# A change to a kernel

A Trainium2 kernel in raw Bass. Each change is traced through the code before it is run; then its result is given, and at the end why.

## The inputs

From the reference program:

~~~python
kernel_name = 'mk_xattn_ffn_d1_seqx_r4_d0751e'
_drawn_inputs = setup_inputs
def setup_inputs(seed: int=0):
    np.random.seed(seed)
    _w = jnp.asarray
    def _rec_inputs():
        import jax
        import jax.numpy as jnp
        _rk = jax.random.key(seed)
        x = -0.000125 + 0.9999 * jax.random.normal(jax.random.fold_in(_rk, 1), (16, 256, 256), jnp.float32)
        _lenS = 256 - jax.random.randint(jax.random.fold_in(_rk, 7), (16,), 0, max(1, 256 // 4) + 1, jnp.int32)
        _lenS2 = 256 - jax.random.randint(jax.random.fold_in(_rk, 8), (16,), 0, max(1, 256 // 4) + 1, jnp.int32)
        _ctx_1024P = jax.random.normal(jax.random.fold_in(_rk, 11), (16, 16, 256), jnp.float32)
        _ctx_1024c = jax.random.dirichlet(jax.random.fold_in(_rk, 511), 0.3 * jnp.ones((16,), jnp.float32), (16, 256))
        _ctx_1024t = jnp.einsum('bsk,bkd->bsd', _ctx_1024c, _ctx_1024P)
        _ctx_1024t = _ctx_1024t * jax.lax.rsqrt(jnp.mean(jnp.square(_ctx_1024t)) + 1e-12) * 0.953939
        ctx_1024 = -1.52775e-05 + 0.999936 * (_ctx_1024t + 0.3 * jax.random.normal(jax.random.fold_in(_rk, 611), (16, 256, 256), jnp.float32))
        return (x, ctx_1024)
    x, ctx_1024 = _rec_inputs()
    def _L0_xattn_setup():
        import jax, jax.numpy as jnp
        import numpy as np
        import math
        NHEADS = 16
        CAUSAL = True
        NEG_INF = -1e+18
        key = jax.random.key(seed)
        kq, kk, kv = jax.random.split(key, 3)
        B, S, D = (4, 2048, 256)
        q = jax.random.normal(kq, (B, S, D), dtype=jnp.float32)
        k = jax.random.normal(kk, (B, S, D), dtype=jnp.float32)
        v = jax.random.normal(kv, (B, S, D), dtype=jnp.float32)
        return {'q': q, 'k': k, 'v': v}
    _L0_xattn_all = _L0_xattn_setup()
    _L0_xattn_in = {k: v for k, v in _L0_xattn_all.items() if k in ()}
    del _L0_xattn_all
    def _L0_ffn_setup():
        import jax, jax.numpy as jnp
        import numpy as np
        B, S, D, H, E = (4, 512, 256, 1024, 8)
        key = jax.random.key(seed)
        ks = jax.random.split(key, 8)
        s_d = 1.0 / np.sqrt(D)
        s_h = 1.0 / np.sqrt(H)
        return {'x': jax.random.normal(ks[0], (B, S, D), dtype=jnp.float32), 'gate_w': jax.random.uniform(ks[1], (E, D), jnp.float32, -s_d, s_d), 'gate_b': jax.random.uniform(ks[2], (E,), jnp.float32, -s_d, s_d), 'w1': jax.random.uniform(ks[3], (E, H, D), jnp.float32, -s_d, s_d), 'b1': jax.random.uniform(ks[4], (E, H), jnp.float32, -s_d, s_d), 'w2': jax.random.uniform(ks[5], (E, D, H), jnp.float32, -s_h, s_h), 'b2': jax.random.uniform(ks[6], (E, D), jnp.float32, -s_h, s_h)}
    _L0_ffn_all = _L0_ffn_setup()
    _L0_ffn_in = {k: v for k, v in _L0_ffn_all.items() if k in ('gate_w', 'gate_b', 'w1', 'b1', 'w2', 'b2')}
    del _L0_ffn_all
    return {'x': x, 'ctx_1024': ctx_1024, 'L0_ffn_gate_w': _L0_ffn_in['gate_w'], 'L0_ffn_gate_b': _L0_ffn_in['gate_b'], 'L0_ffn_w1': _L0_ffn_in['w1'], 'L0_ffn_b1': _L0_ffn_in['b1'], 'L0_ffn_w2': _L0_ffn_in['w2'], 'L0_ffn_b2': _L0_ffn_in['b2']}
def setup_inputs(seed=0):
    import zlib
    import numpy as np
    out = dict(_drawn_inputs(seed))
    spreads = {}
    factors = {'L0_ffn_b1': 5.159, 'L0_ffn_b2': 4.053}
    for name, (base, spread) in spreads.items():
        noise = np.random.default_rng([zlib.crc32(name.encode()), seed]).standard_normal(out[name].shape)
        drawn = base * np.exp(spread * noise) if base else spread * noise
        out[name] = jnp.asarray(drawn.astype(out[name].dtype))
    for name, factor in factors.items():
        out[name] = (out[name] * factor).astype(out[name].dtype)
    return out
~~~

## The kernel

This version passes the check below. Parts that the changes do not touch are left out, as marked.

~~~python
from contextlib import ExitStack
import numpy as np
import concourse.bass as bass
from concourse import mybir
F32 = mybir.dt.float32
F16 = mybir.dt.float16
BF16 = mybir.dt.bfloat16
I32 = mybir.dt.int32
ALU = mybir.AluOpType
ACT = mybir.ActivationFunctionType
AX_X = mybir.AxisListType.X
P = 128
HEADS = 16
EPS = 1e-5
MASKED = -4e18
W1_SCALE = 64.0
W2_SCALE = 128.0
G = 2
SKIPPED_ROW = 1 << 20
class Mark:
    def __init__(self, sem, value, at):
        self.sem, self.value, self.at = sem, value, at
class Queue:
    def __init__(self, sem):
        self.sem, self.steps, self.count, self.free = sem, [], 0, 0.0
    def run(self, engine):
        waited = {}
        for marks, issue, sem, inc in self.steps:
            for m in marks:
                if waited.get(m.sem, 0) < m.value:
                    engine.wait_ge(m.sem, m.value)
                    waited[m.sem] = m.value
            issue(engine).then_inc(sem, inc)
class Op:
    def __init__(self, queue, waits, issue, us, name=None, dma=None, kbytes=0):
        self.queue, self.waits, self.issue, self.us, self.name = queue, waits, issue, us, name
        self.dma, self.kbytes = dma, kbytes
class Order:
    WAKE = 0.13
    def __init__(self):
        self.marks, self.dma_free = {}, 0.0
    def start(self, op):
        at = op.queue.free
        for w in op.waits:
            if w is None:
                continue
# ... lines 47 to 53 left out
        return at
    def commit(self, op, at):
        marks = [w if isinstance(w, Mark) else self.marks[w] for w in op.waits
                 if w is not None and (isinstance(w, Mark) or w[1] >= 0)]
        q = op.queue
        q.free = at + op.us
# ... lines 60 to 71 left out
    def merge(self, lanes):
        wanted = [next(lane, None) for lane in lanes]
        while any(wanted):
            ready = [(self.start(op), n) for n, op in enumerate(wanted) if op is not None]
            ready = [r for r in ready if r[0] is not None]
            if not ready:
                raise RuntimeError(f"every lane waits: {[(n, o.name, o.waits) for n, o in enumerate(wanted) if o]}")
            at, n = min(ready)
            m = self.commit(wanted[n], at)
# ... lines 81 to 84 left out
def xattn_moe_kernel(nc, x, ctx_in, gate_w, gate_b, w1, b1, w2, b2, out):
    T, D = x.shape
    E = gate_b.shape[1]
    H = w1.shape[2] * P // D
    HD = D // HEADS
    KD, KH = D // P, H // P
    NT = T // P
    NG = NT // G
    BANDS = HEADS // 2
    NTILES = NT + E - 1
    STRIDE = T + 2 * P
    ROW = D + 4
    HALF = 512
    SCALE = 1.0 / float(np.sqrt(HD))
    WC = H
    CHUNKS = 2 * E * KD * H // WC
    assert KD * H == KH * D
    dve_us = lambda n: 0.065 + n / 960
    act_us = lambda n: 0.21 + n / 1200
    pool_us = lambda n: 0.1 + n * 0.0021
    pe_us = lambda n: max(n, 64) / 2400 + 0.003
    pe32_us = lambda n: max(0.213, 4 * n / 2400)
    def band_size(b):
        return 2 * G * (2 * b + 2) * HD
    sorted_rows = nc.dram_tensor("sorted_rows", [E * STRIDE, ROW], F32).ap()
    bias_rows = nc.dram_tensor("bias_rows", [E, 3, H + D], BF16).ap()
    stack = ExitStack()
    with stack:
        def sb(name, shape, dt=F32):
            return stack.enter_context(nc.sbuf_tensor(name, shape, dt))
        def ps(name):
            return stack.enter_context(nc.psum_tensor(name, [P, HALF], F32))
        def sem(name):
            return stack.enter_context(nc.semaphore(name))
        ident = sb("ident", [P, P])
        before = sb("before", [P, P], BF16)
        ones_bf = sb("ones_bf", [P, P], BF16)
        ones_row = sb("ones_row", [1, P])
        minus_half = sb("minus_half", [P, G])
        first_wins = sb("first_wins", [P, G, E])
        region = sb("region", [P, G, E])
        gate_sb = sb("gate_sb", [P, KD, E])
        gate_b_sb = sb("gate_b_sb", [1, E])
        w1_hi, w1_lo, w2_hi, w2_lo = [sb(n, [P, E * KD * H], F16) for n in ("w1_hi", "w1_lo", "w2_hi", "w2_lo")]
        XR = 4
        x_sb = sb("x_sb", [P, XR, G * D])
        c_sb = sb("c_sb", [P, 2, G * D])
        vt_sb = sb("vt_sb", [P, 2, G * D])
        q_sb = sb("q_sb", [P, G * D])
        a_sb = sb("a_sb", [P, 2, G * D])
        s_sb = sb("s_sb", [P, G * D])
        d_sb = sb("d_sb", [P, G * D])
        o_sb = sb("o_sb", [P, G * D])
        POOL_BANDS = {"qk": (7, 6), "pv": (7, 6)}
        DVE_BANDS = {k: tuple(b for b in reversed(range(BANDS)) if b not in v) for k, v in POOL_BANDS.items()}
        PR = 2
        prod = sb("prod", [P, PR, max(band_size(b) for v in DVE_BANDS.values() for b in v)])
        pprod_at, n = {}, 0
        for kind, bands in POOL_BANDS.items():
            for b in bands:
                pprod_at[kind, b] = n
                n += band_size(b)
        pprod = sb("pprod", [P, n])
        passed = sb("passed", [P, G, D], BF16)
        xstat = sb("xstat", [P, 2, 4, G])
        rowmax = sb("rowmax", [P, 2, HEADS * G])
        rowsum = sb("rowsum", [P, 2, HEADS * G])
        pay = sb("pay", [P, 2, G, ROW])
        stat1 = sb("stat1", [P, 2, 4, G])
# ... lines 154 to 156 left out
        onehot = sb("onehot", [P, NT, E], BF16)
        seen = sb("seen", [P, NT + 1, E], BF16)
        slot_f = sb("slot_f", [P, G])
        slot_i = sb("slot_i", [P, 2, G], I32)
        used = sb("used", [1, E])
# ... lines 162 to 166 left out
        FR = 4
        rows = sb("rows", [P, FR, ROW])
        brow = sb("brow", [3, 2, H + D], BF16)
        xn2 = sb("xn2", [P, D])
        xt_hi = sb("xt_hi", [P, D], F16)
        xt_lo = sb("xt_lo", [P, D], F16)
        h_parts = sb("h_parts", [P, 2 * 2 * H], F16)
        h_hi = [h_parts[:, n * 2 * H:n * 2 * H + H] for n in range(2)]
        h_lo = [h_parts[:, n * 2 * H + H:(n + 1) * 2 * H] for n in range(2)]
        w_in = [h_parts[:, n * 2 * WC:(n + 1) * 2 * WC].bitcast(F32) for n in range(2)]
        q_ps, a_ps, r_ps, m_ps, h0_ps, h1_ps, y_bank = [ps(n) for n in
            ("q_ps", "a_ps", "r_ps", "m_ps", "h0_ps", "h1_ps", "y_ps")]
        h_ps = (h0_ps, h1_ps)
        xt2_ps, y_ps = m_ps[:, 0:D], y_bank[:, 0:D]
        LG = r_ps[:, 0:G * E]
        RK = r_ps[:, G * E:2 * G * E]
        CN = r_ps[:, 2 * G * E:2 * G * E + E]
        pe, act, dve, pool, sp = [Queue(sem(n)) for n in ("s_pe", "s_act", "s_dve", "s_pool", "s_sp")]
        s_x = [sem(f"s_x{n}") for n in range(XR)]
        s_c = [sem(f"s_c{n}") for n in range(2)]
        s_w = [sem(f"s_w{n}") for n in range(2)]
# ... lines 188 to 194 left out
        KB_GROUP = P * G * D * 4 / 1024
        def load_x():
            for i in range(NG):
                r = i % XR
                yield Op(sp, [("x1", i - XR)], lambda e, i=i, r=r: e.dma_start(x_sb[:, r, :], x_v[i]),
                         0.5, ("x", i), (s_x[r], 16 * (i // XR + 1)), KB_GROUP)
        def load_context():
            for i in range(NG):
                c = i % 2
                yield Op(sp, [("qk", i - 2), ("qk_pool", i - 2), ("vt", i - 2)],
                         lambda e, i=i, c=c: e.dma_start(c_sb[:, c, :], c_v[i]),
                         0.5, ("c", i), (s_c[c], 16 * (i // 2 + 1)), KB_GROUP)
        def weights():
            def load(n):
                src = (w1, w2)[n % 2].rearrange("p e w -> p (e w)")[:, n // 2 * WC:(n // 2 + 1) * WC]
                return Op(sp, [("weight_lo", n - 2)], lambda e: e.dma_start(w_in[n % 2], src),
                          0.5, ("weight_in", n), (s_w[n % 2], 16 * (n // 2 + 1)), P * WC * 4 / 1024)
            yield load(0)
            yield load(1)
            for n in range(CHUNKS):
                cols = slice(n // 2 * WC, (n // 2 + 1) * WC)
                hi, lo, scale = ((w1_hi, w1_lo, W1_SCALE), (w2_hi, w2_lo, W2_SCALE))[n % 2]
                k = yield Op(act, [("weight_in", n)], lambda e, n=n, hi=hi, cols=cols, scale=scale: e.activation(
                    hi[:, cols], w_in[n % 2], ACT.Copy, scale=scale), act_us(WC))
                yield Op(dve, [k], lambda e, n=n, hi=hi, lo=lo, cols=cols, scale=scale: e.scalar_tensor_tensor(
                    out=lo[:, cols], in0=w_in[n % 2], scalar=scale, in1=hi[:, cols], op0=ALU.mult, op1=ALU.subtract),
                    dve_us(WC), ("weight_lo", n))
                if n + 2 < CHUNKS:
                    yield load(n + 2)
            M["weights", 0] = M["weight_lo", CHUNKS - 1]
        def small_constants():
            k = yield Op(pool, [], lambda e: e.memset(ident[:], 1.0), 0.2)
            yield Op(pool, [k], lambda e: e.affine_select(
                out=ident[:], in_=ident[:], compare_op=ALU.is_equal, fill=0.0, base=0,
                pattern=[[-1, P]], channel_multiplier=1), 0.25, ("ident", 0))
            k = yield Op(pool, [], lambda e: e.memset(ones_bf[:], 1.0), 0.2)
            yield Op(pool, [k], lambda e: e.affine_select(
                out=before[:], in_=ones_bf[:], compare_op=ALU.is_gt, fill=0.0, base=0,
                pattern=[[1, P]], channel_multiplier=-1), 0.25, ("before", 0))
            yield Op(pool, [], lambda e: e.memset(minus_half[:], -0.5), 0.1, ("minus_half", 0))
            yield Op(dve, [], lambda e: e.memset(s_sb[:], MASKED), 0.6, ("masked", 0))
            yield Op(dve, [], lambda e: e.memset(seen[:, 0, :], 0.0), 0.1)
            yield Op(dve, [], lambda e: e.memset(ones_row[:], 1.0), 0.1)
            for n in range(E):
                yield Op(dve, [], lambda e, n=n: e.memset(first_wins[:, :, n], float(E - n)), 0.1)
                yield Op(dve, [], lambda e, n=n: e.memset(region[:, :, n], float(n * STRIDE)), 0.1)
                yield Op(dve, [], lambda e, n=n: e.memset(used[:, n:n + 1], float(E - 1 - n) / E), 0.1, ("tables", 0))
        bias_wide = pprod[0:E, 0:H + D]
        bias_parts = pprod[0:E, H + D:H + D + 3 * (H + D) // 2].bitcast(BF16).rearrange("p (n w) -> p n w", n=3)
        def small_inputs():
            yield Op(sp, [], lambda e: e.dma_start(bias_wide[:, 0:H], b1), 0.5, None, (s_bias_in, 32), 32)
            k = yield Op(sp, [], lambda e: e.dma_start(bias_wide[:, H:], b2), 0.5, None, (s_bias_in, 32), 8)
            yield Op(sp, [], lambda e: e.dma_start(gate_sb[:], gate_w), 0.5, None, (s_gate, 32), 8)
            yield Op(sp, [], lambda e: e.dma_start(gate_b_sb[:], gate_b), 0.5, ("gate", 0), (s_gate, 32), 1)
            us = dve_us(H)
            k = yield Op(dve, [k], lambda e: e.tensor_scalar(
                bias_wide[:, 0:H], bias_wide[:, 0:H], W1_SCALE, None, ALU.mult), us)
            k = yield Op(dve, [k], lambda e: e.tensor_scalar(
                bias_wide[:, H:], bias_wide[:, H:], W1_SCALE * W2_SCALE, None, ALU.mult), us)
            for n in range(3):
                k = yield Op(dve, [k], lambda e, n=n: e.tensor_copy(bias_parts[:, n, :], bias_wide), us)
                if n < 2:
                    k = yield Op(dve, [k], lambda e, n=n: e.tensor_tensor(
                        bias_wide, bias_wide, bias_parts[:, n, :], ALU.subtract), us)
            for n in range(3):
                yield Op(sp, [k], lambda e, n=n: e.dma_start(bias_rows[:, n, :], bias_parts[:, n, :]),
                         0.5, ("bias_rows", 0), (s_bias_out, 48), 8)
        def ln_stats(src, st, passed, waits):
            for g in range(G):
                k = yield Op(act, waits, lambda e, g=g: e.activation(
                    passed(g), src(g), ACT.Identity, accum_out=st[:, 0, g:g + 1]), act_us(D) + 0.09)
            k = yield Op(pool, [k], lambda e: e.tensor_scalar(
# ... lines 267 to 274 left out
        def x_stats():
            for i in range(NG):
                st = xstat[:, i % 2]
                x_g = lambda g, i=i: x_sb[:, i % XR, g * D:(g + 1) * D]
                k = yield from ln_stats(x_g, st, lambda g: passed[:, g],
                                        [("x", i), ("q_psum", i - 2), ("q", i - 2), ("q_shift", i - 1)])
                k = yield Op(pool, [k, ("minus_half", 0)], lambda e, st=st: e.tensor_tensor(
                    st[:, 2, :], st[:, 1, :], minus_half[:], ALU.pow), 0.63)
                yield Op(pool, [k], lambda e, st=st: e.tensor_tensor(
                    st[:, 3, :], st[:, 0, :], st[:, 2, :], ALU.mult), 0.15, ("q_shift", i))
        def queries(dst, name, frees):
            for i in range(NG):
                st = xstat[:, i % 2]
                for g in range(G):
                    o = dst.rearrange("p (h g d) -> p g h d", h=HEADS, g=G)[:, g]
                    s = x_sb[:, i % XR, g * D:(g + 1) * D].rearrange("p (h d) -> p h d", h=HEADS)
                    yield Op(act, [("q_shift", i)] + frees(i), lambda e, g=g, o=o, s=s, st=st: e.activation(
                        o, s, ACT.Identity, scale=st[:, 2, g:g + 1], bias=st[:, 3, g:g + 1]),
                        act_us(D) + 0.1, (name, i) if g == G - 1 else None)
        def turned_values():
            for i in range(NG):
                v = c_sb[:, i % 2, :].rearrange("p (g k d) -> p g d k", g=G, k=HEADS)
                o = vt_sb[:, i % 2, :].rearrange("p (g d k) -> p g d k", g=G, k=HEADS)
                for g in range(G):
                    yield Op(act, [("c", i), ("pv", i - 2), ("pv_pool", i - 2)],
                             lambda e, g=g, o=o, v=v: e.copy(o[:, g], v[:, g]), act_us(D),
                             ("vt", i) if g == G - 1 else None)
        def qk_operands(b, q, c):
            K = 2 * b + 2
            q_ = q[:, 2 * b * G * HD:(2 * b + 2) * G * HD].rearrange("p (qg d) -> p qg d", d=HD)
            c_ = c.rearrange("p (g k d) -> p g (k d)", g=G, k=HEADS)[:, :, 0:K * HD]
            return (q_.unsqueeze(2).to_broadcast([P, 2 * G, K, HD]),
                    c_.unsqueeze(1).to_broadcast([P, 2, G, K * HD]))
        def pv_operands(b, a, v):
            K = 2 * b + 2
            a_ = a[:, 2 * b * G * HEADS:(2 * b + 2) * G * HEADS].rearrange("p (qg k) -> p qg k", k=HEADS)[:, :, 0:K]
            v_ = v.rearrange("p (gd k) -> p gd k", k=HEADS)[:, :, 0:K]
            return (a_.unsqueeze(2).to_broadcast([P, 2 * G, HD, K]),
                    v_.unsqueeze(1).to_broadcast([P, 2, G * HD, K]))
        def product(queue, kind, i, b, dst, waits, name):
            n, K = band_size(b), 2 * b + 2
            on_pool = queue is pool
            if kind == "qk":
                in0, in1 = qk_operands(b, (q_sb if on_pool else q_ps)[:], c_sb[:, i % 2, :])
                o = dst[:, 0:n].rearrange("p (qg k d) -> p qg k d", qg=2 * G, k=K)
            else:
                in0, in1 = pv_operands(b, a_sb[:, i % 2, :] if on_pool else a_ps[:], vt_sb[:, i % 2, :])
                o = dst[:, 0:n].rearrange("p (qg d k) -> p qg d k", qg=2 * G, k=K)
            return Op(queue, waits, lambda e: e.tensor_tensor(o, in0, in1, ALU.mult),
                      (pool_us if on_pool else dve_us)(n), name)
        def band_sum(kind, i, b, src, waits, name):
            n, K = band_size(b), 2 * b + 2
            if kind == "qk":
                o = s_sb[:, 2 * b * G * HEADS:(2 * b + 2) * G * HEADS] \
                    .rearrange("p (qg k) -> p qg k", k=HEADS)[:, :, 0:K]
                v = src[:, 0:n].rearrange("p (qg k d) -> p qg k d", k=K, d=HD)
            else:
                o = o_sb[:, 2 * b * G * HD:(2 * b + 2) * G * HD]
                v = src[:, 0:n].rearrange("p (qgd k) -> p qgd k", k=K)
            return Op(dve, waits, lambda e: e.tensor_reduce(o, v, AX_X, ALU.add), dve_us(n), name)
        def pool_products():
            def one(kind, i):
                ready = [("q", i), ("c", i)] if kind == "qk" else [("a", i), ("vt", i)]
                for b in POOL_BANDS[kind]:
                    yield product(pool, kind, i, b, pprod[:, pprod_at[kind, b]:],
                                  ready + [(kind + "_sum", i - 1, b), ("bias_rows", 0)], (kind + "_product", i, b))
                M[kind + "_pool", i] = M[kind + "_product", i, POOL_BANDS[kind][-1]]
            yield from one("qk", 0)
            for i in range(NG):
                if i + 1 < NG:
                    yield from one("qk", i + 1)
                yield from one("pv", i)
        prod_free = [None] * PR
        prod_next = [0]
        def vector_bands(kind, i):
            if kind == "qk":
                ready, free = [("q_psum", i), ("c", i)], [("minus_max", i - 1), ("masked", 0)]
            else:
                ready, free = [("a_psum", i), ("vt", i)], [("attended", i - 1)]
            behind = None
            own = DVE_BANDS[kind]
            for n, b in enumerate(own):
                r = prod_next[0] % PR
                prod_next[0] += 1
                k = yield product(dve, kind, i, b, prod[:, r, :], ready + [prod_free[r]],
                                  (kind, i) if n == len(own) - 1 else None)
                if behind:
                    pb, pr, pk = behind
                    prod_free[pr] = yield band_sum(kind, i, pb, prod[:, pr, :], [pk] + free, (kind + "_sum", i, pb))
                behind = (b, r, k)
            for n, b in enumerate(POOL_BANDS[kind]):
                yield band_sum(kind, i, b, pprod[:, pprod_at[kind, b]:], [(kind + "_product", i, b)] + free,
                               (kind + "_sum", i, b))
                if n == 0:
                    pb, pr, pk = behind
                    prod_free[pr] = yield band_sum(kind, i, pb, prod[:, pr, :], [pk] + free, (kind + "_sum", i, pb))
        def attention():
            for i in range(NG + 1):
                if i < NG:
                    yield from vector_bands("qk", i)
                    sums = [("qk_sum", i, b) for b in range(BANDS)]
                    s = s_sb[:]
                    corner = bass.AP(tensor=s.tensor, offset=s.offset + 1, ap=[
                        list(s.ap[0]), [2 * G * HEADS + 2, BANDS], [HEADS, G]])
                    k = yield Op(dve, sums, lambda e, corner=corner: e.memset(corner, MASKED), 0.08)
                    yield Op(dve, [k, ("minus_max", i - 2)], lambda e, i=i: e.tensor_reduce(
                        rowmax[:, i % 2, :], s_sb[:].rearrange("p (qg k) -> p qg k", k=HEADS), AX_X, ALU.max),
                        dve_us(G * D), ("max", i))
                if i > 0:
                    j = i - 1
                    yield Op(dve, [("a", j), ("attended", j - 2)], lambda e, j=j: e.tensor_reduce(
                        rowsum[:, j % 2, :], a_sb[:, j % 2, :].rearrange("p (qg k) -> p qg k", k=HEADS),
                        AX_X, ALU.add), dve_us(G * D), ("sum", j))
                    yield from vector_bands("pv", j)
                    yield Op(dve, [("sum", j)], lambda e, j=j: e.reciprocal(
                        rowsum[:, j % 2, :], rowsum[:, j % 2, :]), 0.27, ("inverse", j))
        def softmax():
            for i in range(NG):
                st = s_sb[:].rearrange("p (qg k) -> p qg k", k=HEADS)
                mx = rowmax[:, i % 2, :].unsqueeze(2).to_broadcast([P, HEADS * G, HEADS])
                dt = d_sb[:].rearrange("p (qg k) -> p qg k", k=HEADS)
                yield Op(pool, [("max", i), ("a", i - 1), ("a_psum", i - 1)],
                         lambda e, st=st, mx=mx, dt=dt: e.tensor_tensor(dt, st, mx, ALU.subtract),
                         pool_us(G * D), ("minus_max", i))
                yield Op(act, [("minus_max", i), ("pv_pool", i - 2), ("sum", i - 2)],
                         lambda e, i=i: e.activation(a_sb[:, i % 2, :], d_sb[:], ACT.Exp, scale=SCALE),
                         act_us(G * D), ("a", i))
                yield Op(act, [("minus_max", i), ("pv", i - 1)],
                         lambda e: e.activation(a_ps[:], d_sb[:], ACT.Exp, scale=SCALE),
                         act_us(G * D), ("a_psum", i))
        def residual(i):
            r = i % 2
            o = o_sb[:].rearrange("p (qg d) -> p qg d", d=HD)
            inv = rowsum[:, r, :].unsqueeze(2).to_broadcast([P, HEADS * G, HD])
            k = yield Op(pool, [("inverse", i)] + [("pv_sum", i, b) for b in range(BANDS)],
                         lambda e: e.tensor_tensor(o, o, inv, ALU.mult), pool_us(G * D))
            for g in range(G):
                xo = x_sb[:, i % XR, g * D:(g + 1) * D].rearrange("p (q d) -> p q d", q=HEADS)
                oo = o_sb[:].rearrange("p (q g d) -> p g q d", q=HEADS, g=G)[:, g]
                po = pay[:, r, g, 0:D].rearrange("p (q d) -> p q d", q=HEADS)
                yield Op(pool, [k, ("scatter", i - 2), ("q", i), ("q_psum", i)],
                         lambda e, xo=xo, oo=oo, po=po: e.tensor_tensor(po, xo, oo, ALU.add),
                         pool_us(D), ("x1", i) if g == G - 1 else None)
            M["attended", i] = M["x1", i]
        def row_tails(i):
            r = i % 2
            yield Op(pool, [("scatter", i - 2)], lambda e: e.iota(
                pay[:, r, :, :].bitcast(I32)[:, :, D + 2], pattern=[[1, G]], base=i * P * G, channel_multiplier=G),
                0.08, ("ids", i))
            yield Op(pool, [("scatter", i - 2)], lambda e: e.memset(pay[:, r, :, D + 3], 0.0), 0.04, ("pad", i))
# ... lines 425 to 449 left out
        def choose(i):
# ... lines 451 to 453 left out
            oh = onehot[:, i * G:(i + 1) * G, :]
            k = yield Op(dve, [("logits", i)], lambda e: e.tensor_reduce(top[:, 0, :], lg, AX_X, ALU.max), 0.08)
            k = yield Op(dve, [k], lambda e: e.tensor_tensor(v[0], lg, bc(0), ALU.is_ge), 0.08)
            k = yield Op(dve, [k, ("tables", 0)], lambda e: e.tensor_tensor(v[1], v[0], first_wins[:], ALU.mult), 0.08)
            k = yield Op(dve, [k], lambda e: e.tensor_reduce(top[:, 1, :], v[1], AX_X, ALU.max), 0.08)
            k = yield Op(dve, [k], lambda e: e.tensor_tensor(oh, v[1], bc(1), ALU.is_equal), 0.08, ("hot", i))
            for n in range(i * G, (i + 1) * G):
                k = yield Op(dve, [k], lambda e, n=n: e.tensor_tensor(
                    seen[:, n + 1, :], seen[:, n, :], onehot[:, n, :], ALU.add), 0.08, ("seen", i))
        def rank(i):
            for g in range(G):
                n = i * G + g
                o = RK[:, g * E:(g + 1) * E]
                yield Op(pe, [("hot", i), ("before", 0)], lambda e, n=n, o=o: e.matmul(
                    o, before[:], onehot[:, n, :], start=True, stop=False), 0.06)
                yield Op(pe, [("seen", i)], lambda e, n=n, o=o: e.matmul(
                    o, ones_bf[:], seen[:, n, :], start=False, stop=True), 0.06)
            yield Op(pe, [], lambda e: e.matmul(CN, ones_bf[:], seen[:, (i + 1) * G, :], start=True, stop=True),
                     0.06, ("ranked", i))
# ... lines 473 to 489 left out
        def picks_after(i):
            n = (i + 1) * G * P - E * (P - 1)
            return NTILES if i == NG - 1 else max(0, (n - 1) // P + 1)
# ... lines 493 to 512 left out
        def fill():
            filler = prod[:, 0, 0:2 * ROW].rearrange("p (r c) -> p r c", r=2)
            k = yield Op(dve, [("ranked", NG - 1)], lambda e: e.tensor_copy(count_i[:], CN[0:1, :]), 0.08)
            k2 = yield Op(pool, [("pv_sum", NG - 1, b) for b in range(BANDS)],
                          lambda e: e.memset(filler, 0.0), 0.6)
            k2 = yield Op(pool, [k2], lambda e: e.memset(filler.bitcast(I32)[:, :, D + 2], SKIPPED_ROW), 0.1)
            for n in range(E):
                def issue(eng, n=n):
                    count = eng.value_load(count_i[0:1, n:n + 1], min_val=0, max_val=T)
                    row = nc.snap(count + n * STRIDE, min_val=0, max_val=E * STRIDE - 2 * P)
                    return eng.dma_start(
                        sorted_rows[bass.ds(row, 2 * P), :].rearrange("(p r) c -> p r c", r=2), filler)
                yield Op(sp, [k, k2], issue, 0.6, ("filled", 0), (s_fill, 16 * E), 260)
        def routing():
            for i in range(NG):
                yield from residual(i)
                yield from row_tails(i)
                yield from gate(i)
                yield from choose(i)
                yield from rank(i)
                yield from scatter(i)
                for j in range(picks_after(i - 1) if i else 0, picks_after(i)):
                    yield from pick(j, i)
            yield from fill()
        def fetch():
            for j in range(NTILES):
                r, i = j % FR, group_of[j]
                waits = [("plan", j), ("scatter", i), ("scatter", i - 1), ("stored", j - FR)]
                if i == NG - 1:
                    waits.append(("filled", 0))
                def issue_rows(eng, j=j, r=r):
                    u = eng.value_load(plan[0:1, j:j + 1], min_val=0, max_val=E * (T + P))
                    row = nc.snap((u & (E - 1)) * STRIDE + (u >> (E.bit_length() - 1)),
                                  min_val=0, max_val=E * STRIDE - P)
                    return eng.dma_start(rows[:, r, :], sorted_rows[bass.ds(row, P), :])
                def issue_bias(eng, j=j, r=r):
                    u = eng.value_load(plan[0:1, j:j + 1], min_val=0, max_val=E * (T + P))
                    e_ = nc.snap(u & (E - 1), min_val=0, max_val=E - 1)
                    return eng.dma_start(brow[:, j % 2, :].unsqueeze(1), bias_rows[bass.ds(e_, 1), :, :]
                                         .rearrange("e n w -> n e w"))
                yield Op(sp, waits, issue_rows, 0.7, ("rows", j), (s_rows[r], 16 * (j // FR + 1)), 130)
                yield Op(sp, [("plan", j), ("bias_rows", 0), ("down", j - 2)], issue_bias, 0.6,
                         ("brow", j), (s_brow[j % 2], 16 * (j // 2 + 1)), 8)
# ... lines 556 to 570 left out
            def first(eng):
                u = eng.value_load(plan[0:1, j:j + 1], min_val=0, max_val=E * (T + P))
                weights_at[j] = nc.snap((u & (E - 1)) * (KD * H), min_val=0, max_val=(E - 1) * KD * H)
                return eng.matmul(h_ps[0][:, 0:P], brow[:, j % 2, 0:P], ones_bf[0:3, :], start=True, stop=False)
# ... lines 575 to 591 left out
        def down(j):
            yield Op(pe, [("y", j - 1), ("h_lo", j, 0)], lambda e: e.matmul(
                y_ps, ones_bf[0:3, :], brow[:, j % 2, H:H + D], start=True, stop=False), pe_us(D))
            for n in range(KH):
                for h, w in ((h_hi, w2_hi), (h_hi, w2_lo), (h_lo, w2_hi)):
                    last = n == KH - 1 and h is h_lo
                    yield Op(pe, [("h_lo", j, n * P // HALF)], lambda e, n=n, h=h, w=w, last=last: e.matmul(
                        y_ps, h[j % 2][:, n * P:(n + 1) * P], w[:, bass.ds(weights_at[j] + n * D, D)],
                        start=False, stop=last), pe_us(D), ("down", j) if last else None)
        def ups():
            for j in range(NTILES):
                yield from up(j)
        def downs():
            for j in range(NTILES):
                yield from down(j)
        def relus():
            for j in range(NTILES):
                for c in range(H // HALF):
                    cols = slice(c * HALF, (c + 1) * HALF)
                    k = yield Op(act, [("up_part", j, c), ("down", j - 2), ("weights", 0)],
                                 lambda e, j=j, c=c, cols=cols: e.activation(h_hi[j % 2][:, cols], h_ps[c][:], ACT.Relu),
                                 act_us(HALF))
                    yield Op(dve, [k, ("down", j - 2)], lambda e, j=j, c=c, cols=cols: e.scalar_tensor_tensor(
                        out=h_lo[j % 2][:, cols], in0=h_ps[c][:], scalar=0.0, in1=h_hi[j % 2][:, cols],
                        op0=ALU.max, op1=ALU.subtract), dve_us(HALF), ("h_lo", j, c))
        def results():
            for j in range(NTILES):
                r = j % FR
                k = yield Op(dve, [("down", j)], lambda e, r=r: e.scalar_tensor_tensor(
                    out=rows[:, r, 0:D], in0=y_ps, scalar=1.0 / (W1_SCALE * W2_SCALE), in1=rows[:, r, 0:D],
                    op0=ALU.mult, op1=ALU.add), dve_us(D), ("y", j))
                yield Op(pool, [k], lambda e, r=r: e.indirect_dma_start(
                    out=out, out_offset=bass.IndirectOffsetOnAxis(
                        ap=rows[:, r, :].bitcast(I32)[:, D + 2:D + 3], axis=0),
                    in_=rows[:, r, 0:D], in_offset=None, bounds_check=T - 1, oob_is_err=False),
                    1.04, ("stored", j), (s_out[r], 16 * (j // FR + 1)), 128)
        order = Order()
        M = order.marks
        order.merge([
            load_x(), load_context(), small_constants(), small_inputs(), routing(), fetch(), results(),
            expert_inputs(), relus(),
            downs(), ups(), softmax(), x_stats(),
            queries(q_ps[:], "q_psum", lambda i: [("qk", i - 1)]),
            queries(q_sb[:], "q", lambda i: [("qk_pool", i - 1)]),
            turned_values(), pool_products(), attention(), weights(),
        ])
        block = stack.enter_context(nc.Block())
        @block.sync
        def _(eng):
            sp.run(eng)
            for r in range(FR):
                eng.wait_ge(s_out[r], 16 * ((NTILES - r + FR - 1) // FR))
        @block.scalar
        def _(eng):
            act.run(eng)
        @block.vector
        def _(eng):
            dve.run(eng)
        @block.gpsimd
        def _(eng):
            pool.run(eng)
        @block.tensor
        def _(eng):
            pe.run(eng)
def kernel(x, ctx_1024, L0_ffn_gate_w, L0_ffn_gate_b, L0_ffn_w1, L0_ffn_b1, L0_ffn_w2, L0_ffn_b2):
    import concourse.bacc as bacc
    from concourse.bass_utils import run_bass_kernel_spmd
    B, S, D = x.shape
    E, H, _ = L0_ffn_w1.shape
# ... lines 661 to 672 left out
    args = [nc.dram_tensor(n, a.shape, mybir.dt.from_np(a.dtype), kind="ExternalInput").ap() for n, a in arrays.items()]
    res = nc.dram_tensor("result", (B * S, D), F32, kind="ExternalOutput").ap()
# ... lines 675 to 678 left out
~~~

## The check

Each version is built for the chip and then run in the instruction-level simulator with its race detector on. The run must end, and the outputs must be finite and agree with the reference within bounds. A version can fail by a data race, a semaphore race, a deadlock, NaN or inf, wrong values, a read of memory that it has not written, or a refusal by the build. The simulator fills memory that was never written with NaN and refuses most reads of bytes that still belong to an earlier tile.

## Change 1, to the kernel above

~~~diff
--- before.py
+++ after.py
@@ -13,8 +13,7 @@
 HEADS = 16
 EPS = 1e-5
 MASKED = -4e18
-W1_SCALE = 64.0
-W2_SCALE = 128.0
+W_SCALE = 64.0
 G = 2
 SKIPPED_ROW = 1 << 20
 class Mark:
@@ -117,6 +116,8 @@
         def sem(name):
             return stack.enter_context(nc.semaphore(name))
         ident = sb("ident", [P, P])
+        scaled_ident = sb("scaled_ident", [P, P])
+        minus_ident = sb("minus_ident", [P, P], F16)
         before = sb("before", [P, P], BF16)
         ones_bf = sb("ones_bf", [P, P], BF16)
         ones_row = sb("ones_row", [1, P])
@@ -126,7 +127,7 @@
         gate_sb = sb("gate_sb", [P, KD, E])
         gate_b_sb = sb("gate_b_sb", [1, E])
         w1_hi, w1_lo, w2_hi, w2_lo = [sb(n, [P, E * KD * H], F16) for n in ("w1_hi", "w1_lo", "w2_hi", "w2_lo")]
-        XR = 4
+        XR = 3
         x_sb = sb("x_sb", [P, XR, G * D])
         c_sb = sb("c_sb", [P, 2, G * D])
         vt_sb = sb("vt_sb", [P, 2, G * D])
@@ -135,16 +136,13 @@
         s_sb = sb("s_sb", [P, G * D])
         d_sb = sb("d_sb", [P, G * D])
         o_sb = sb("o_sb", [P, G * D])
-        POOL_BANDS = {"qk": (7, 6), "pv": (7, 6)}
-        DVE_BANDS = {k: tuple(b for b in reversed(range(BANDS)) if b not in v) for k, v in POOL_BANDS.items()}
+        DVE_BANDS = tuple(reversed(range(BANDS - 2)))
+        TOP = 4
+        TQ = HEADS - TOP
+        TC = TOP * G * HEADS
         PR = 2
-        prod = sb("prod", [P, PR, max(band_size(b) for v in DVE_BANDS.values() for b in v)])
-        pprod_at, n = {}, 0
-        for kind, bands in POOL_BANDS.items():
-            for b in bands:
-                pprod_at[kind, b] = n
-                n += band_size(b)
-        pprod = sb("pprod", [P, n])
+        prod = sb("prod", [P, PR, band_size(DVE_BANDS[0])])
+        pprod = sb("pprod", [P, 2, TC * HD])
         passed = sb("passed", [P, G, D], BF16)
         xstat = sb("xstat", [P, 2, 4, G])
         rowmax = sb("rowmax", [P, 2, HEADS * G])
@@ -174,8 +172,8 @@
         h_hi = [h_parts[:, n * 2 * H:n * 2 * H + H] for n in range(2)]
         h_lo = [h_parts[:, n * 2 * H + H:(n + 1) * 2 * H] for n in range(2)]
         w_in = [h_parts[:, n * 2 * WC:(n + 1) * 2 * WC].bitcast(F32) for n in range(2)]
-        q_ps, a_ps, r_ps, m_ps, h0_ps, h1_ps, y_bank = [ps(n) for n in
-            ("q_ps", "a_ps", "r_ps", "m_ps", "h0_ps", "h1_ps", "y_ps")]
+        q_ps, a_ps, r_ps, m_ps, h0_ps, h1_ps, y_bank, top_ps = [ps(n) for n in
+            ("q_ps", "a_ps", "r_ps", "m_ps", "h0_ps", "h1_ps", "y_ps", "top_ps")]
         h_ps = (h0_ps, h1_ps)
         xt2_ps, y_ps = m_ps[:, 0:D], y_bank[:, 0:D]
         LG = r_ps[:, 0:G * E]
@@ -207,26 +205,37 @@
         def weights():
             def load(n):
                 src = (w1, w2)[n % 2].rearrange("p e w -> p (e w)")[:, n // 2 * WC:(n // 2 + 1) * WC]
-                return Op(sp, [("weight_lo", n - 2)], lambda e: e.dma_start(w_in[n % 2], src),
+                return Op(sp, [("weight_lo", n - 2, WC // HALF - 1)], lambda e: e.dma_start(w_in[n % 2], src),
                           0.5, ("weight_in", n), (s_w[n % 2], 16 * (n // 2 + 1)), P * WC * 4 / 1024)
             yield load(0)
             yield load(1)
             for n in range(CHUNKS):
-                cols = slice(n // 2 * WC, (n // 2 + 1) * WC)
-                hi, lo, scale = ((w1_hi, w1_lo, W1_SCALE), (w2_hi, w2_lo, W2_SCALE))[n % 2]
-                k = yield Op(act, [("weight_in", n)], lambda e, n=n, hi=hi, cols=cols, scale=scale: e.activation(
-                    hi[:, cols], w_in[n % 2], ACT.Copy, scale=scale), act_us(WC))
-                yield Op(dve, [k], lambda e, n=n, hi=hi, lo=lo, cols=cols, scale=scale: e.scalar_tensor_tensor(
-                    out=lo[:, cols], in0=w_in[n % 2], scalar=scale, in1=hi[:, cols], op0=ALU.mult, op1=ALU.subtract),
-                    dve_us(WC), ("weight_lo", n))
+                at = n // 2 * WC
+                hi, lo = ((w1_hi, w1_lo), (w2_hi, w2_lo))[n % 2]
+                high = yield Op(act, [("weight_in", n)], lambda e, n=n, hi=hi, at=at: e.activation(
+                    hi[:, at:at + WC], w_in[n % 2], ACT.Copy, scale=W_SCALE), act_us(WC))
+                for c in range(WC // HALF):
+                    cols = slice(at + c * HALF, at + (c + 1) * HALF)
+                    yield Op(pe, [("weight_in", n), ("weight_lo", n - 1, c), ("scaled_ident", 0)],
+                             lambda e, n=n, c=c: e.matmul(
+                                 h_ps[c][:], scaled_ident[:], w_in[n % 2][:, c * HALF:(c + 1) * HALF],
+                                 start=True, stop=False), pe32_us(HALF))
+                    k = yield Op(pe, [high, ("minus_ident", 0)], lambda e, c=c, hi=hi, cols=cols: e.matmul(
+                        h_ps[c][:], minus_ident[:], hi[:, cols], start=False, stop=True), pe_us(HALF))
+                    yield Op(act, [k], lambda e, c=c, lo=lo, cols=cols: e.copy(lo[:, cols], h_ps[c][:]),
+                             act_us(HALF), ("weight_lo", n, c))
                 if n + 2 < CHUNKS:
                     yield load(n + 2)
-            M["weights", 0] = M["weight_lo", CHUNKS - 1]
+            M["weights", 0] = M["weight_lo", CHUNKS - 1, WC // HALF - 1]
         def small_constants():
             k = yield Op(pool, [], lambda e: e.memset(ident[:], 1.0), 0.2)
             yield Op(pool, [k], lambda e: e.affine_select(
                 out=ident[:], in_=ident[:], compare_op=ALU.is_equal, fill=0.0, base=0,
                 pattern=[[-1, P]], channel_multiplier=1), 0.25, ("ident", 0))
+            yield Op(pool, [("ident", 0)], lambda e: e.tensor_scalar(
+                scaled_ident[:], ident[:], W_SCALE, 0.0, ALU.mult, ALU.add), 0.25, ("scaled_ident", 0))
+            yield Op(pool, [("ident", 0)], lambda e: e.tensor_scalar(
+                minus_ident[:], ident[:], -1.0, 0.0, ALU.mult, ALU.add), 0.25, ("minus_ident", 0))
             k = yield Op(pool, [], lambda e: e.memset(ones_bf[:], 1.0), 0.2)
             yield Op(pool, [k], lambda e: e.affine_select(
                 out=before[:], in_=ones_bf[:], compare_op=ALU.is_gt, fill=0.0, base=0,
@@ -239,8 +248,8 @@
                 yield Op(dve, [], lambda e, n=n: e.memset(first_wins[:, :, n], float(E - n)), 0.1)
                 yield Op(dve, [], lambda e, n=n: e.memset(region[:, :, n], float(n * STRIDE)), 0.1)
                 yield Op(dve, [], lambda e, n=n: e.memset(used[:, n:n + 1], float(E - 1 - n) / E), 0.1, ("tables", 0))
-        bias_wide = pprod[0:E, 0:H + D]
-        bias_parts = pprod[0:E, H + D:H + D + 3 * (H + D) // 2].bitcast(BF16).rearrange("p (n w) -> p n w", n=3)
+        bias_wide = pprod[0:E, 0, 0:H + D]
+        bias_parts = pprod[0:E, 1, 0:3 * (H + D) // 2].bitcast(BF16).rearrange("p (n w) -> p n w", n=3)
         def small_inputs():
             yield Op(sp, [], lambda e: e.dma_start(bias_wide[:, 0:H], b1), 0.5, None, (s_bias_in, 32), 32)
             k = yield Op(sp, [], lambda e: e.dma_start(bias_wide[:, H:], b2), 0.5, None, (s_bias_in, 32), 8)
@@ -248,9 +257,9 @@
             yield Op(sp, [], lambda e: e.dma_start(gate_b_sb[:], gate_b), 0.5, ("gate", 0), (s_gate, 32), 1)
             us = dve_us(H)
             k = yield Op(dve, [k], lambda e: e.tensor_scalar(
-                bias_wide[:, 0:H], bias_wide[:, 0:H], W1_SCALE, None, ALU.mult), us)
+                bias_wide[:, 0:H], bias_wide[:, 0:H], W_SCALE, None, ALU.mult), us)
             k = yield Op(dve, [k], lambda e: e.tensor_scalar(
-                bias_wide[:, H:], bias_wide[:, H:], W1_SCALE * W2_SCALE, None, ALU.mult), us)
+                bias_wide[:, H:], bias_wide[:, H:], W_SCALE * W_SCALE, None, ALU.mult), us)
             for n in range(3):
                 k = yield Op(dve, [k], lambda e, n=n: e.tensor_copy(bias_parts[:, n, :], bias_wide), us)
                 if n < 2:
@@ -311,17 +320,15 @@
             v_ = v.rearrange("p (gd k) -> p gd k", k=HEADS)[:, :, 0:K]
             return (a_.unsqueeze(2).to_broadcast([P, 2 * G, HD, K]),
                     v_.unsqueeze(1).to_broadcast([P, 2, G * HD, K]))
-        def product(queue, kind, i, b, dst, waits, name):
+        def product(kind, i, b, dst, waits, name):
             n, K = band_size(b), 2 * b + 2
-            on_pool = queue is pool
             if kind == "qk":
-                in0, in1 = qk_operands(b, (q_sb if on_pool else q_ps)[:], c_sb[:, i % 2, :])
+                in0, in1 = qk_operands(b, q_ps[:], c_sb[:, i % 2, :])
                 o = dst[:, 0:n].rearrange("p (qg k d) -> p qg k d", qg=2 * G, k=K)
             else:
-                in0, in1 = pv_operands(b, a_sb[:, i % 2, :] if on_pool else a_ps[:], vt_sb[:, i % 2, :])
+                in0, in1 = pv_operands(b, a_ps[:], vt_sb[:, i % 2, :])
                 o = dst[:, 0:n].rearrange("p (qg d k) -> p qg d k", qg=2 * G, k=K)
-            return Op(queue, waits, lambda e: e.tensor_tensor(o, in0, in1, ALU.mult),
-                      (pool_us if on_pool else dve_us)(n), name)
+            return Op(dve, waits, lambda e: e.tensor_tensor(o, in0, in1, ALU.mult), dve_us(n), name)
         def band_sum(kind, i, b, src, waits, name):
             n, K = band_size(b), 2 * b + 2
             if kind == "qk":
@@ -332,18 +339,42 @@
                 o = o_sb[:, 2 * b * G * HD:(2 * b + 2) * G * HD]
                 v = src[:, 0:n].rearrange("p (qgd k) -> p qgd k", k=K)
             return Op(dve, waits, lambda e: e.tensor_reduce(o, v, AX_X, ALU.add), dve_us(n), name)
-        def pool_products():
+        def top_products():
             def one(kind, i):
-                ready = [("q", i), ("c", i)] if kind == "qk" else [("a", i), ("vt", i)]
-                for b in POOL_BANDS[kind]:
-                    yield product(pool, kind, i, b, pprod[:, pprod_at[kind, b]:],
-                                  ready + [(kind + "_sum", i - 1, b), ("bias_rows", 0)], (kind + "_product", i, b))
-                M[kind + "_pool", i] = M[kind + "_product", i, POOL_BANDS[kind][-1]]
-            yield from one("qk", 0)
+                if kind == "qk":
+                    ready, dst = [("q", i), ("c", i), ("bias_rows", 0)], pprod[:, 0, :]
+                    fixed = q_sb[:, TQ * G * HD:].rearrange("p (q g d) -> p q g d", q=TOP, g=G)
+                    moving = c_sb[:, i % 2, :].rearrange("p (g kd) -> p g kd", g=G)
+                else:
+                    ready, dst = [("a", i), ("vt", i), ("bias_rows", 0)], pprod[:, 1, :]
+                    fixed = a_sb[:, i % 2, TQ * G * HEADS:].rearrange("p (q g k) -> p q g k", q=TOP, g=G)
+                    moving = vt_sb[:, i % 2, :].rearrange("p (g dk) -> p g dk", g=G)
+                o = dst.rearrange("p (qg m n) -> p qg m n", qg=TOP * G, m=HEADS)
+                fixed = fixed.rearrange("p q g n -> p (q g) n").unsqueeze(2).to_broadcast([P, TOP * G, HEADS, HD])
+                moving = moving.unsqueeze(1).to_broadcast([P, TOP, G, HEADS * HD])
+                return Op(pool, ready + [(kind + "_top_added", i - 1)],
+                          lambda e: e.tensor_tensor(o, fixed, moving, ALU.mult), pool_us(TC * HD), (kind + "_pool", i))
+            yield one("qk", 0)
             for i in range(NG):
                 if i + 1 < NG:
-                    yield from one("qk", i + 1)
-                yield from one("pv", i)
+                    yield one("qk", i + 1)
+                yield one("pv", i)
+        def top_sums():
+            def one(kind, i, bank_read):
+                src = pprod[:, ("qk", "pv").index(kind), :].rearrange("p (c n) -> p c n", n=HD)
+                acc = top_ps[:, ("qk", "pv").index(kind) * TC:][:, 0:TC]
+                for n in range(HD):
+                    yield Op(pe, [(kind + "_pool", i), bank_read, ("ident", 0)],
+                             lambda e, n=n: e.matmul(acc, ident[:], src[:, :, n], start=n == 0, stop=n == HD - 1),
+                             pe32_us(TC), (kind + "_top_added", i))
+                free, dst = [(("minus_max", i - 1), s_sb), (("attended", i - 1), o_sb)][kind == "pv"]
+                return (yield Op(act, [(kind + "_top_added", i), free, ("masked", 0)],
+                                 lambda e: e.copy(dst[:, TQ * G * HEADS:], acc), act_us(TC), (kind + "_top", i)))
+            k = yield from one("qk", 0, None)
+            for i in range(NG):
+                if i + 1 < NG:
+                    k = yield from one("qk", i + 1, k)
+                k = yield from one("pv", i, k)
         prod_free = [None] * PR
         prod_next = [0]
         def vector_bands(kind, i):
@@ -352,31 +383,29 @@
             else:
                 ready, free = [("a_psum", i), ("vt", i)], [("attended", i - 1)]
             behind = None
-            own = DVE_BANDS[kind]
-            for n, b in enumerate(own):
-                r = prod_next[0] % PR
-                prod_next[0] += 1
-                k = yield product(dve, kind, i, b, prod[:, r, :], ready + [prod_free[r]],
-                                  (kind, i) if n == len(own) - 1 else None)
+            for b in DVE_BANDS + (None,):
+                if b is not None:
+                    r = prod_next[0] % PR
+                    prod_next[0] += 1
+                    k = yield product(kind, i, b, prod[:, r, :], ready + [prod_free[r]],
+                                      (kind, i) if b == DVE_BANDS[-1] else None)
                 if behind:
                     pb, pr, pk = behind
                     prod_free[pr] = yield band_sum(kind, i, pb, prod[:, pr, :], [pk] + free, (kind + "_sum", i, pb))
                 behind = (b, r, k)
-            for n, b in enumerate(POOL_BANDS[kind]):
-                yield band_sum(kind, i, b, pprod[:, pprod_at[kind, b]:], [(kind + "_product", i, b)] + free,
-                               (kind + "_sum", i, b))
-                if n == 0:
-                    pb, pr, pk = behind
-                    prod_free[pr] = yield band_sum(kind, i, pb, prod[:, pr, :], [pk] + free, (kind + "_sum", i, pb))
         def attention():
             for i in range(NG + 1):
                 if i < NG:
                     yield from vector_bands("qk", i)
-                    sums = [("qk_sum", i, b) for b in range(BANDS)]
+                    sums = [("qk_sum", i, b) for b in DVE_BANDS] + [("qk_top", i)]
                     s = s_sb[:]
                     corner = bass.AP(tensor=s.tensor, offset=s.offset + 1, ap=[
                         list(s.ap[0]), [2 * G * HEADS + 2, BANDS], [HEADS, G]])
                     k = yield Op(dve, sums, lambda e, corner=corner: e.memset(corner, MASKED), 0.08)
+                    for q in range(TQ, HEADS - 2, 2):
+                        late = s[:, q * G * HEADS:(q + 2) * G * HEADS] \
+                            .rearrange("p (qg k) -> p qg k", k=HEADS)[:, :, q + 2:]
+                        k = yield Op(dve, [("qk_top", i)], lambda e, late=late: e.memset(late, MASKED), 0.08)
                     yield Op(dve, [k, ("minus_max", i - 2)], lambda e, i=i: e.tensor_reduce(
                         rowmax[:, i % 2, :], s_sb[:].rearrange("p (qg k) -> p qg k", k=HEADS), AX_X, ALU.max),
                         dve_us(G * D), ("max", i))
@@ -406,7 +435,7 @@
             r = i % 2
             o = o_sb[:].rearrange("p (qg d) -> p qg d", d=HD)
             inv = rowsum[:, r, :].unsqueeze(2).to_broadcast([P, HEADS * G, HD])
-            k = yield Op(pool, [("inverse", i)] + [("pv_sum", i, b) for b in range(BANDS)],
+            k = yield Op(pool, [("inverse", i), ("pv_top", i)] + [("pv_sum", i, b) for b in DVE_BANDS],
                          lambda e: e.tensor_tensor(o, o, inv, ALU.mult), pool_us(G * D))
             for g in range(G):
                 xo = x_sb[:, i % XR, g * D:(g + 1) * D].rearrange("p (q d) -> p q d", q=HEADS)
@@ -513,7 +542,7 @@
         def fill():
             filler = prod[:, 0, 0:2 * ROW].rearrange("p (r c) -> p r c", r=2)
             k = yield Op(dve, [("ranked", NG - 1)], lambda e: e.tensor_copy(count_i[:], CN[0:1, :]), 0.08)
-            k2 = yield Op(pool, [("pv_sum", NG - 1, b) for b in range(BANDS)],
+            k2 = yield Op(pool, [("pv_sum", NG - 1, b) for b in DVE_BANDS],
                           lambda e: e.memset(filler, 0.0), 0.6)
             k2 = yield Op(pool, [k2], lambda e: e.memset(filler.bitcast(I32)[:, :, D + 2], SKIPPED_ROW), 0.1)
             for n in range(E):
@@ -618,7 +647,7 @@
             for j in range(NTILES):
                 r = j % FR
                 k = yield Op(dve, [("down", j)], lambda e, r=r: e.scalar_tensor_tensor(
-                    out=rows[:, r, 0:D], in0=y_ps, scalar=1.0 / (W1_SCALE * W2_SCALE), in1=rows[:, r, 0:D],
+                    out=rows[:, r, 0:D], in0=y_ps, scalar=1.0 / (W_SCALE * W_SCALE), in1=rows[:, r, 0:D],
                     op0=ALU.mult, op1=ALU.add), dve_us(D), ("y", j))
                 yield Op(pool, [k], lambda e, r=r: e.indirect_dma_start(
                     out=out, out_offset=bass.IndirectOffsetOnAxis(
@@ -633,7 +662,7 @@
             downs(), ups(), softmax(), x_stats(),
             queries(q_ps[:], "q_psum", lambda i: [("qk", i - 1)]),
             queries(q_sb[:], "q", lambda i: [("qk_pool", i - 1)]),
-            turned_values(), pool_products(), attention(), weights(),
+            turned_values(), top_products(), top_sums(), attention(), weights(),
         ])
         block = stack.enter_context(nc.Block())
         @block.sync
~~~

### Trace

1. Hunks in order.
- `W1_SCALE`, `W2_SCALE` become `W_SCALE = 64.0`.
- New SBUF tensors `scaled_ident` (F32) and `minus_ident` (F16).
- `XR` goes 4 to 3: `x_sb` slots and `s_x` semaphores.
- `POOL_BANDS` goes; `DVE_BANDS` = 5..0, `TOP`=4, `TQ`=12, `TC`=128; `pprod` is resized.
- An eighth PSUM tensor, `top_ps`.
- `weights()`: the low part comes from two matmuls into `h_ps[c]` and an ACT copy, replacing a DVE op.
- Two Pool `tensor_scalar` ops make the identities.
- `bias_parts` moves within `pprod`; the second bias's scale changes.
- `product` is DVE only; `top_products` (Pool) and `top_sums` (PE, ACT) are new.
- `vector_bands` loses the Pool band sums; `attention` gains `late` memsets.
- `residual`, `fill`, `results` and the lane list follow.

2. Scales. Could one place keep the old factor? Weights carry 64 each, the first bias 64, the second 64*64, and `results` divides by `W_SCALE * W_SCALE`. A w2 element is at most 1/32, so 64x gives 2; its F16 residue is near 1e-3 with subnormal steps of 6e-8. The two parts keep about fp32 accuracy. The scales agree.

3. Space. SBUF per partition: +512 and +256 for the identities, -2048 for `x_sb`. `pprod` was 2*(1024+896)*4 = 15360 and is now 2*2048*4 = 16384, +1024. Net -256 bytes. PSUM: eight [P,512] F32 tensors, 2 KiB each, fill exactly the eight banks that the Trainium skill (PSUM page) gives. `prod` rows stay at `band_size(5)` = 768, above the filler's 520.

4. `XR = 3`. Load i waits `("x1", i - 3)`. x1(i) itself waits `("q", i)` and `("q_psum", i)`, so every printed reader of the slot is behind it. Does the shorter ring make a cycle? Pool order is qk(i+1), then pv(i). x(i+1) needs x1(i-2), which needs pv(i-2), and that is two products earlier. For i=3: slot 0, value 16*2, wait x1(0). No cycle closes.

5. Weights. CHUNKS = 32, and `WC // HALF` = 2. For n=0 the wait `("weight_lo", -1, c)` has a negative index and is skipped. ACT writes `hi`; PE computes 64*w with an F32 pair, then adds -hi with an F16 pair, `start=False, stop=True`, waiting on `high` and `minus_ident`. ACT copies to `lo`. For n=1, c=0 PE waits for `("weight_lo", 0, 0)`, so the bank has been read. Load n+2 waits for `("weight_lo", n, 1)`, which is behind both fp32 reads of `w_in[n % 2]` and behind the earlier ACT read. F32 and F16 are mixed only between instructions, never within one. n=31 sets `M["weights", 0]` to the last copy. PE wrote the residue on full 128-row regions, so no stale bit matters.

6. `h_ps` is now shared by `weights` and `up`. Could `up(0)` put its `start=True` bias matmul on `h_ps[0]` between the two weight matmuls? `relus` waits `("weights", 0)`, but that does not order the PE writes. The waits of the op that issues `first` are left out. Weight reads in `up` need the weights complete, yet which matmul carries that wait is not visible. This remains open and is not evidence of a fault.

7. Identities. Pool writes `ident`, then both copies after waiting `("ident", 0)`, with legal SBUF operands and distinct outputs. Each PE reader waits the name that covers its bytes.

8. `pprod` as bias scratch. `bias_wide` takes 1280 of 2048 floats in half 0; `bias_parts` takes 1920 of 2048 in half 1. Both kinds of top product wait `("bias_rows", 0)`, value 48, the count of all three DMAs. Which of the three marks was committed does not matter, since the value is the same.

9. Top product shapes. qk: `q_sb[:, 384:]` gives [P,8,16,16] after broadcast, c gives [P,4,2,256], output [P,8,16,16]; 2048 elements each in the order q,g,k,d. pv: `a_sb` by k against `vt` by (d,k), same counts. Summing n leaves (qg,k) and (qg,d), which match columns 384:512 of `s_sb` and `o_sb`. All keys of a and vt are written, and masked a is 0. The values are right.

10. `top_sums`. `src[:, :, n]` is [P,128] with step 16, and `acc` is 128 columns of `top_ps`. The two kinds share the bank: would ACT read it while PE writes? qk(1) waits k = copy of qk(0); pv(0) waits the copy of qk(1); qk(2) waits the copy of pv(0). Every group is read before the next starts, so neither a collision nor a cleared open group arises. The closures hold locals of one generator call, so late issue reads the right `acc`, `src` and `dst`.

11. All 16 matmuls carry the name `(kind + "_top_added", i)`. Can the Pool product i+1 be committed with an early matmul's mark and overwrite `pprod` under later reads? The ACT copy is in the same lane after n=15 and takes the last mark. For Pool, `merge` takes `min(ready)`: the next matmul starts at `pe.free`, while the Pool product starts no earlier than the mark, plus `WAKE` if the unseen part of `start` adds it. The tight case is qk(1), directly behind qk(0); at that time the lanes with lower index on PE (`routing`, `expert_inputs`, `ups`, `downs`) have no work, and a tie with `weights` goes to `top_sums`.

12. Later groups under the same question. `ups` and `downs` win ties, so a chain can be broken by a burst: up is about 3 us, down 2.7 us, perhaps two tiles. Between qk(i) and qk(i+1) Pool must run pv(i-1) (4.4 us), and q(i+1) needs x(i+1), held behind x1(i-2). A group costs DVE and Pool 15 us or more, so qk products are about a period apart. An early mark needs a longer break than a two-tile burst. It is possible in principle; nothing shows it happening. `start` and `commit` are partly left out.

13. Masking. The top copy overwrites the initial MASKED in columns 384:512. Who masks queries 12..15? `corner` steps 66, so b=6 hits query 12 key 13 and b=7 query 14 key 15. `range(12, 14, 2)` gives q=12 only: queries 12 and 13, keys 14 and 15. Queries 14 and 15 have no further future key. Both memsets wait `qk_top`. The max waits the last memset's count, and the Vector queue is strict FIFO, so that count covers the corner.

14. WAR on the destinations. The copy to `s_sb` waits `minus_max(i-1)`, behind max(i-1) and its memsets, and `("masked", 0)`. The copy to `o_sb` waits `attended(i-1)`. `residual` waits `pv_top` and the six `pv_sum`. DVE bands write columns 0:384 only, disjoint from ACT's.

15. `vector_bands` with bands 5..0 and None: product 5 in slot 0, product 4 in slot 1, sum 5, product 3 in slot 0 after `prod_free[0]`, and so on; the None trip sums band 0. `(kind, i)` is on band 0's product. Six products use an even number of slots.

16. Weighing. No certain fault was found. The riskiest new access is Pool's write of `pprod` against the PE reads of the previous chain, closed by `ready + [(kind + "_top_added", i - 1)]` if the chain was committed whole. The next is `h_ps` shared with `up`, whose waits are unseen. The first would appear as a race. The forecast is a pass, with those two as the remaining risk.

Verdict before the run: it passes the check (chance of passing: 70 in 100).

### Result

The version failed with a data race.

~~~text
RaceCondition: Single-core race (core 0)
READ(pprod) without proper synchronization with prior op WRITE(pprod) which is Pool instruction #177, but this READ is only synchronized with Pool instructions through #173.
Prior Instruction I-5327 :  PL TensorTensor wait:S[s_pe]>=917 out=[dt.float32@pprod_set:[[4096, 128], [1, 2048]]] in=[dt.float32@q_sb_set+384:[[512, 128], [16, 8], [0, 16], [1, 16]], dt.float32@c_sb_set:[[1024, 128], [0, 4], [1, 512]]] op=AluOpType.mult  update:S[s_pool]++1
Current Instruction I-7938 :  PE Matmult out=[dt.float32@top_ps_set:[[512, 128], [1, 128]]] in=[dt.float32@pprod_set+5:[[4096, 128], [16, 128]], dt.float32@ident_set:[[128, 128], [1, 128]]] start_tensor_calc=False stop_tensor_calc=False tile_size=(128, 128) tile_position=(0, 0)  update:S[s_pe]++1
~~~

## Trying a fix

Steps 11 and 12 found this and left it as unlikely. Pool #177, a qk product waiting s_pe>=917, holds an early mark of the previous chain, whose n=5 matmul (pprod+5) reads afterwards, ordered only through Pool #173. Only the last matmul may publish the name.

~~~diff
--- before.py
+++ after.py
@@ -367,5 +367,5 @@
                     yield Op(pe, [(kind + "_pool", i), bank_read, ("ident", 0)],
                              lambda e, n=n: e.matmul(acc, ident[:], src[:, :, n], start=n == 0, stop=n == HD - 1),
-                             pe32_us(TC), (kind + "_top_added", i))
+                             pe32_us(TC), (kind + "_top_added", i) if n == HD - 1 else None)
                 free, dst = [(("minus_max", i - 1), s_sb), (("attended", i - 1), o_sb)][kind == "pv"]
                 return (yield Op(act, [(kind + "_top_added", i), free, ("masked", 0)],
~~~

With the name on n=15 alone, the next product of either kind waits behind all sixteen reads, and the ACT copy still finds its mark. No cycle arises: chain i needs only product i, and product i+1 needs chain i. Space and semaphore counts stay. The remaining risks are the sharing of `h_ps` with `up`, whose waits are unseen, and wrong values that the race hid. Chance of passing: 80 in 100.

The patched version passed the check.

The run confirms that the race is gone and no further fault shows; the patched version was not run on a chip. The patch cures the fault and gives up only Pool's start before a chain ends. The forecast's "chain i needs only product i" is false: every chain but the first also waits on `bank_read`, the copy of the chain before it in the shared bank, though no cycle follows. The lines of `commit` that record a mark under a name, and those of `start` that hold back an op whose name has no mark yet, are left out; the message and the passing run agree with this reading. `("tables", 0)`, on eight memsets and awaited in `choose`, has the same form and is unmended.

## Why change 1 failed

A wait on a compute op's mark covers the op whose mark its name held when the waiter was committed, and the compute ops before it on that queue, but none after it; the Trainium skill (TensorE page) says matmuls complete in program order, so the last mark covers the chain. Before, `(kind + "_sum", i - 1, b)` named one band sum. On a chip the scores could come out wrong: engines synchronize only through semaphores, so the remaining matmuls could add the next group's products to this group's scores.

The trace in hindsight. Step 11 posed the right question, and step 12 waved it off: "It is possible in principle; nothing shows it happening." It assumed that the gap between qk products exceeds any break in the chain. That gap was measured from the Pool product, but the matmuls also wait for `bank_read`, the copy of the previous chain in the shared bank. For pv that copy waits for `("attended", i - 1)`, so a chain can start late and use up the slack. The "15 us or more" and the burst lengths were estimates, and they left this late start out.

No timing was needed. `min(ready)` chooses by start and then lane number, and `downs()` and `ups()` stand before `top_sums()`, so they win ties, as step 12 itself noted. Nothing keeps the sixteen ops together. Step 16's "if the chain was committed whole" was the unproved premise.

Step 16's second concern, `h_ps` shared with `up`, stands unchanged in the patched version, which passed the check. Step 4 miscounts: in Pool's order the product pv(i-2) is three products before qk(i+1), not two; its conclusion is not affected.

To carry over. When a generator merged with other lanes puts one completion name on several ops, check that no waiter in another lane can take from the name a count below that of the last op it depends on, unless another wait orders the rest. Estimated durations do not order the accesses.
